# Bilinear interactions of forty embedded fields, then a three-layer perceptron

A Trainium2 kernel in raw Bass, and a series of changes to it. Each change is traced through the code, then its result is given.

Pool gathers the embedding rows of each two-field unit, PE transposes them into `t_ps` (the two hot units come from one-hot matmuls instead), and ACT copies them to `x` and, for units 12 to 19, to `x_quad`. In 50 rounds of four duos, PE multiplies `w` by `x` into three slots of `y_ps`, DVE multiplies by the second field into `prod`, and PE sums over partitions into `z_ps` two rounds later. In some quad rounds Pool first adds the high halves of `prod` onto the low ones, so that PE sums only two duos. ACT saves each block of eight rounds to `zT`, and three dense layers follow. Semaphores order everything: counts such as `y_ready`, `prod_ready`, `added` and `summed` pass work forward and give slots back.

## The inputs

The reference program's inputs, by name, type and shape:

~~~text
dense_ctx: float32 [512, 16]
ids: int32 [512, 40]
tbl_0: float32 [125000, 64]
tbl_1: float32 [12500, 64]
tbl_2: float32 [1000, 64]
tbl_3: float32 [1000, 64]
tbl_4: float32 [1000, 64]
tbl_5: float32 [125000, 64]
tbl_6: float32 [1250, 64]
tbl_7: float32 [12500, 64]
tbl_8: float32 [1250, 64]
tbl_9: float32 [12500, 64]
tbl_10: float32 [12500, 64]
tbl_11: float32 [125000, 64]
tbl_12: float32 [1000, 64]
tbl_13: float32 [12500, 64]
tbl_14: float32 [1250, 64]
tbl_15: float32 [12500, 64]
tbl_16: float32 [1250, 64]
tbl_17: float32 [1000, 64]
tbl_18: float32 [1250, 64]
tbl_19: float32 [1250, 64]
tbl_20: float32 [1250, 64]
tbl_21: float32 [1250, 64]
tbl_22: float32 [1250, 64]
tbl_23: float32 [1250, 64]
tbl_24: float32 [1000, 64]
tbl_25: float32 [1250, 64]
tbl_26: float32 [12500, 64]
tbl_27: float32 [1000, 64]
tbl_28: float32 [1000, 64]
tbl_29: float32 [1000, 64]
tbl_30: float32 [1250, 64]
tbl_31: float32 [1250, 64]
tbl_32: float32 [1000, 64]
tbl_33: float32 [1000, 64]
tbl_34: float32 [1000, 64]
tbl_35: float32 [1000, 64]
tbl_36: float32 [1000, 64]
tbl_37: float32 [1000, 64]
tbl_38: float32 [1250, 64]
tbl_39: float32 [1250, 64]
W_top1: float32 [796, 512]
b_top1: float32 [512]
W_top2: float32 [512, 256]
b_top2: float32 [256]
W_top3: float32 [256, 1]
L0_rec_W: float32 [780, 64, 64]
~~~

## The kernel

This version passes the check below.

~~~python
from contextlib import ExitStack
import concourse.bass as bass
from concourse import mybir
F32 = mybir.dt.float32
I32 = mybir.dt.int32
ALU = mybir.AluOpType
ACT = mybir.ActivationFunctionType
ROWS = 128
BANK = 512
FIELDS = 40
DIM = 64
BATCH = 512
DENSE = 16
CHUNKS = BATCH // ROWS
UNITS = FIELDS // 2
QUAD = 32
ROUND = 4
DUO_SLOTS = 3
PROD_ROUNDS = 4
PROD_SLOTS = PROD_ROUNDS * ROUND
LAG = 2
GATHER_SLOTS = 4
W_SLOTS = 8
PAIRED = 12
QUADS = (UNITS - PAIRED) // 2
BLOCK_ROUNDS = QUAD // 4
DENSE_AT = 104
GATHERS_A_ROUND = 2
def pair_index(i, j):
    return i * FIELDS - i * (i + 1) // 2 + (j - i - 1)
HOT_FIELDS = [2, 3, 4, 12]
HOT_UNITS = len(HOT_FIELDS) // 2
LANES = 125
HOT_SLOTS = 3
FIELD_ORDER = HOT_FIELDS + [f for f in range(FIELDS) if f not in HOT_FIELDS]
def fields_of(u):
    return FIELD_ORDER[2 * u], FIELD_ORDER[2 * u + 1]
class Plan:
    def __init__(self):
        pairs = []
        for u in range(PAIRED):
            pairs += [("pair", k, u) for k in range(u)]
            if u % 2:
                pairs.append(("own", u - 1, u))
        assert len(pairs) % ROUND == 0
        self.rounds = [pairs[i:i + ROUND] for i in range(0, len(pairs), ROUND)]
        self.quad_start = []
        inside = []
        for c in range(QUADS):
            u = PAIRED + 2 * c
            self.quad_start.append(len(self.rounds))
            inside += [("pair", u, u + 1), ("own", u, u + 1)]
            if len(inside) == ROUND:
                self.rounds.append(inside)
                inside = []
            for k in range(0, u, 2):
                self.rounds.append([("low", k, c), ("low", k + 1, c), ("high", k, c), ("high", k + 1, c)])
        assert not inside
        self.duos = [d for r in self.rounds for d in r]
        self.blocks = -(-len(self.rounds) // BLOCK_ROUNDS)
        self.tail_rows = 4 * (len(self.rounds) - BLOCK_ROUNDS * (self.blocks - 1))
        self.first_shared = self.quad_start[1] - 2
        self.added = [r for r in range(self.first_shared, len(self.rounds), 2) if self.is_quad(r)]
    def is_quad(self, r):
        return self.rounds[r][0][0] == "low"
    def first_round(self, u):
        if u >= PAIRED:
            return self.quad_start[(u - PAIRED) // 2]
        return next(d for d, duo in enumerate(self.duos) if u in duo[1:]) // ROUND
    def transposed_at(self, u):
        if u >= PAIRED:
            return ROUND * (self.first_round(u) - 2 + u % 2)
        return next(d for d, duo in enumerate(self.duos) if u in duo[1:])
    def tile_pairs(self, d, half):
        kind, k, c = self.duos[d]
        if kind == "own":
            a, b = fields_of(c if half else k)
            return ((b, a, slice(0, DIM)), None) if half else (None, (a, b, slice(0, DIM)))
        i = fields_of(k)[half]
        if kind == "pair":
            return tuple((i, j, slice(0, DIM)) for j in fields_of(c))
        part = slice(0, DIM // 2) if kind == "low" else slice(DIM // 2, DIM)
        u = PAIRED + 2 * c
        return tuple((i, j, part) for j in fields_of(u) + fields_of(u + 1))
    def place(self, d, half):
        r, n = divmod(d, ROUND)
        row = 4 * (r % BLOCK_ROUNDS)
        if not self.is_quad(r):
            row += 2 * (n // 2)
        return r // BLOCK_ROUNDS, 2 * (n % 2) + half, row
def dlrm_tower(nc, ids, hot_ids, lane_rows, tables, w1_in, w2_in, head_in, dense_in, w_in, identity, selector, out):
    plan = Plan()
    NBLK = plan.blocks
    H1 = w1_in.shape[2]
    H2 = w2_in.shape[2]
    M1, M2 = H1 // ROWS, H2 // ROWS
    TAIL_K = DENSE_AT + DENSE
    with ExitStack() as ctx:
        def sb(name, shape, dt=F32):
            return ctx.enter_context(nc.sbuf_tensor(name, shape, dt))
        def psum(name, shape):
            return ctx.enter_context(nc.psum_tensor(name, shape, F32))
        def sem(name):
            return ctx.enter_context(nc.semaphore(name))
        ids_sb = sb("ids_sb", [ROWS, CHUNKS, FIELDS], I32)
        ident = sb("ident", [ROWS, ROWS])
        select = sb("select", [ROWS, 2, 2 * QUAD])
        per_lane = lane_rows.shape[1]
        hot_ids_sb = sb("hot_ids_sb", [LANES, HOT_UNITS, 2, BATCH], I32)
        lane_rows_sb = sb("lane_rows_sb", [LANES, per_lane])
        hot_tables = sb("hot_tables", [LANES, HOT_UNITS, 2, per_lane * DIM])
        hot = sb("hot", [LANES, HOT_SLOTS, 2, BATCH])
        gathered = sb("gathered", [ROWS, GATHER_SLOTS, CHUNKS, 2 * DIM])
        x = sb("x", [ROWS, UNITS, BATCH])
        x_quad = sb("x_quad", [ROWS, 2 * QUADS, BATCH])
        w = sb("w", [ROWS, W_SLOTS, ROUND, ROWS])
        prod = sb("prod", [ROWS, PROD_SLOTS, 2, BATCH])
        zT = sb("zT", [ROWS, NBLK, BATCH])
        w1 = sb("w1", [ROWS, NBLK, H1])
        w2 = sb("w2", [ROWS, M1, H2])
        head = sb("head", [ROWS, M1 + 2 * M2])
        y_row = sb("y_row", [1, BATCH])
        h1 = [prod[:, m // 2, m % 2, :] for m in range(M1)]
        h2 = [prod[:, M1 // 2 + m // 2, m % 2, :] for m in range(M2)]
        b1, b2, w3 = head[:, 0:M1], head[:, M1:M1 + M2], head[:, M1 + M2:M1 + 2 * M2]
        y_ps = psum("y_ps", [ROWS, DUO_SLOTS, 2, BANK])
        z_ps = psum("z_ps", [ROWS, BANK])
        t_ps = psum("t_ps", [ROWS, BANK])
        h1_ps = [t_ps[:, :], y_ps[:, 0, 0, :], y_ps[:, 0, 1, :], y_ps[:, 1, 0, :]]
        h2_ps = [y_ps[:, 1, 1, :], y_ps[:, 2, 0, :]]
        out_ps = y_ps[0:1, 2, 1, :]
        assert M1 == len(h1_ps) and M2 == len(h2_ps)
        ids_loaded = sem("ids_loaded")
        ident_loaded = sem("ident_loaded")
        select_loaded = sem("select_loaded")
        head_loaded = sem("head_loaded")
        w1_loaded = sem("w1_loaded")
        dense_loaded = sem("dense_loaded")
        lane_rows_loaded = sem("lane_rows_loaded")
        hot_ids_loaded = [sem(f"hot_ids_loaded{u}") for u in range(HOT_UNITS)]
        hot_tables_loaded = [sem(f"hot_tables_loaded{u}") for u in range(HOT_UNITS)]
        hot_ready = sem("hot_ready")
        hot_used = sem("hot_used")
        w_loaded = [sem(f"w_loaded{s}") for s in range(W_SLOTS)]
        unit_gathered = [sem(f"unit_gathered{s}") for s in range(GATHER_SLOTS)]
        unit_transposed = sem("unit_transposed")
        x_ready = sem("x_ready")
        quad_ready = sem("quad_ready")
        y_ready = sem("y_ready")
        prod_ready = sem("prod_ready")
        added = [sem(f"added{s}") for s in range(2)]
        summed = sem("summed")
        z_saved = sem("z_saved")
        tail_saved = sem("tail_saved")
        h1_summed = sem("h1_summed")
        h1_ready = sem("h1_ready")
        h2_summed = sem("h2_summed")
        h2_ready = sem("h2_ready")
        out_summed = sem("out_summed")
        out_ready = sem("out_ready")
        out_stored = sem("out_stored")
        block = ctx.enter_context(nc.Block())
        @block.sync
        def _(sp):
            sp.dma_start(ids_sb[:, :, :], ids).then_inc(ids_loaded, 16)
            for u in range(HOT_UNITS):
                sp.dma_start(hot_ids_sb[:, u, :, :],
                             hot_ids[u:u + 1, :, :].broadcast_to([LANES, 2, BATCH])).then_inc(hot_ids_loaded[u], 16)
            sp.dma_start(ident[:, :], identity).then_inc(ident_loaded, 16)
            for r in range(len(plan.rounds)):
                slot = r % W_SLOTS
                if r == 2:
                    sp.wait_ge(x_ready, 1)
                if r >= W_SLOTS:
                    sp.wait_ge(y_ready, ROUND * (r - W_SLOTS + 1))
                sp.dma_start(w[:, slot, :, :], w_in[:, ROUND * r:ROUND * (r + 1), :]).then_inc(w_loaded[slot], 16)
            sp.wait_ge(out_ready, 1)
            sp.dma_start(out.rearrange("b o -> o b"), y_row[:, :]).then_inc(out_stored, 16)
            sp.wait_ge(out_stored, 16)
        @block.gpsimd
        def _(pool):
            pool.wait_ge(ids_loaded, 16)
            def gather(g):
                u, part = divmod(g, 2 * CHUNKS)
                s, c = divmod(part, CHUNKS)
                f = fields_of(u)[s]
                slot = u % GATHER_SLOTS
                if part == 0 and u >= HOT_UNITS + GATHER_SLOTS:
                    pool.wait_ge(unit_transposed, u - HOT_UNITS - GATHER_SLOTS + 1)
                nc.gpsimd.indirect_dma_start(
                    gathered[:, slot, c, s * DIM:(s + 1) * DIM], None, tables[f][:, :],
                    bass.IndirectOffsetOnAxis(ap=ids_sb[:, c, f:f + 1], axis=0),
                ).then_inc(unit_gathered[slot], 16)
            gathers = 2 * CHUNKS * UNITS
            g = 2 * CHUNKS * HOT_UNITS
            while g < 2 * CHUNKS * (PAIRED + 4):
                gather(g)
                g += 1
            for r in range(plan.first_shared, len(plan.rounds)):
                for _ in range(GATHERS_A_ROUND):
                    if g < gathers:
                        gather(g)
                        g += 1
                if r in plan.added:
                    for n in range(2):
                        low = (ROUND * r + n) % PROD_SLOTS
                        high = low + 2
                        pool.wait_ge(prod_ready, ROUND * r + n + 3)
                        pool.dma_start(prod[:, low, :, :], prod[:, high, :, :],
                                       accum_op=ALU.add).then_inc(added[plan.added.index(r) % 2], 16)
        @block.scalar
        def _(act):
            act.dma_start(lane_rows_sb[:, :], lane_rows).then_inc(lane_rows_loaded, 16)
            for u in range(HOT_UNITS):
                for s, f in enumerate(fields_of(u)):
                    act.dma_start(hot_tables[:, u, s, :],
                                  tables[f].rearrange("(p q) e -> p (q e)", q=per_lane)).then_inc(
                                      hot_tables_loaded[u], 16)
            act.dma_start(select[:, :, :], selector).then_inc(select_loaded, 16)
            act.dma_start(head[:, :], head_in).then_inc(head_loaded, 16)
            act.dma_start(zT[DENSE_AT:TAIL_K, NBLK - 1, :], dense_in).then_inc(dense_loaded, 16)
            def save_x(u):
                if u < HOT_UNITS:
                    act.wait_ge(hot_used, per_lane * (u + 1))
                else:
                    act.wait_ge(unit_transposed, u - HOT_UNITS + 1)
                nc.scalar.copy(x[:, u, :], t_ps[:, :]).then_inc(x_ready, 1)
                if u >= PAIRED:
                    act.wait_ge(x_ready, u + 1)
                    for s in range(2):
                        for h in range(2):
                            n = 2 * (u % 2) + s
                            last = nc.scalar.copy(x_quad[n * QUAD:(n + 1) * QUAD, u - PAIRED - u % 2 + h, :],
                                                  x[s * DIM + h * QUAD:s * DIM + (h + 1) * QUAD, u, :])
                    last.then_inc(quad_ready, 1)
            def save_z(b):
                act.wait_ge(summed, BLOCK_ROUNDS * (b + 1))
                nc.scalar.copy(zT[:, b, :], z_ps[:, :]).then_inc(z_saved, 1)
            for r in range(len(plan.rounds)):
                for d in range(ROUND * r, ROUND * (r + 1)):
                    for u in range(UNITS):
                        if plan.transposed_at(u) == d:
                            save_x(u)
                if r == 12:
                    act.dma_start(w1[:, :, :], w1_in).then_inc(w1_loaded, 16)
                    act.dma_start(w2[:, :, :], w2_in).then_inc(w1_loaded, 16)
                if (r - LAG) % BLOCK_ROUNDS == BLOCK_ROUNDS - 1 and r >= LAG:
                    save_z((r - LAG) // BLOCK_ROUNDS)
            act.wait_ge(summed, len(plan.rounds))
            nc.scalar.copy(zT[0:3 * QUAD, NBLK - 1, :], z_ps[0:3 * QUAD, :]).then_inc(z_saved, 1)
            act.wait_ge(head_loaded, 16)
            for m in range(M1):
                act.wait_ge(h1_summed, m + 1)
                nc.scalar.activation(h1[m], h1_ps[m], ACT.Relu, bias=b1[:, m:m + 1]).then_inc(h1_ready, 1)
            for m in range(M2):
                act.wait_ge(h2_summed, m + 1)
                nc.scalar.activation(h2[m], h2_ps[m], ACT.Relu, bias=b2[:, m:m + 1]).then_inc(h2_ready, 1)
            act.wait_ge(out_summed, 1)
            nc.scalar.copy(y_row[:, :], out_ps).then_inc(out_ready, 1)
        @block.vector
        def _(dve):
            dve.wait_ge(lane_rows_loaded, 16)
            for u in range(HOT_UNITS):
                dve.wait_ge(hot_ids_loaded[u], 16)
                for q in range(per_lane):
                    n = per_lane * u + q
                    if n >= HOT_SLOTS:
                        dve.wait_ge(hot_used, n - HOT_SLOTS + 1)
                    nc.vector.tensor_scalar(hot[:, n % HOT_SLOTS, :, :], hot_ids_sb[:, u, :, :],
                                            lane_rows_sb[:, q:q + 1], None, ALU.is_equal).then_inc(hot_ready, 1)
            have = {"x": 0, "quads": 0}
            for d, (kind, k, c) in enumerate(plan.duos):
                r = d // ROUND
                if kind in ("low", "high"):
                    if c >= have["quads"]:
                        have["quads"] = c + 1
                        dve.wait_ge(quad_ready, 2 * have["quads"])
                    n = 2 * c if kind == "low" else 2 * c + 1
                    factor = x_quad[:, n:n + 1, :].broadcast_to([ROWS, 2, BATCH])
                else:
                    if c >= have["x"]:
                        have["x"] = c + 1
                        dve.wait_ge(x_ready, have["x"])
                    if kind == "own":
                        factor = x[:, k:k + 2, :]
                    else:
                        factor = x[:, c:c + 1, :].broadcast_to([ROWS, 2, BATCH])
                dve.wait_ge(y_ready, d + 1)
                if d % ROUND == 0 and r >= PROD_ROUNDS:
                    dve.wait_ge(summed, r - PROD_ROUNDS + 1)
                nc.vector.tensor_tensor(prod[:, d % PROD_SLOTS, :, :], y_ps[:, d % DUO_SLOTS, :, :], factor,
                                        ALU.mult).then_inc(prod_ready, 1)
            dve.wait_ge(summed, len(plan.rounds))
            nc.vector.tensor_copy(zT[3 * QUAD:3 * QUAD + plan.tail_rows, NBLK - 1, :],
                                  z_ps[3 * QUAD:3 * QUAD + plan.tail_rows, :]).then_inc(tail_saved, 1)
        @block.tensor
        def _(pe):
            def pick_unit(u):
                pe.wait_ge(hot_tables_loaded[u], 32)
                if u:
                    pe.wait_ge(x_ready, u)
                for q in range(per_lane):
                    n = per_lane * u + q
                    pe.wait_ge(hot_ready, n + 1)
                    for s in range(2):
                        last = nc.tensor.matmul(t_ps[s * DIM:(s + 1) * DIM, :],
                                                hot_tables[:, u, s, q * DIM:(q + 1) * DIM],
                                                hot[:, n % HOT_SLOTS, s, :], start=q == 0, stop=q == per_lane - 1)
                    last.then_inc(hot_used, 1)
            def transpose_unit(u):
                turn = (u - HOT_UNITS) // GATHER_SLOTS + 1
                pe.wait_ge(unit_gathered[u % GATHER_SLOTS], 16 * 2 * CHUNKS * turn)
                pe.wait_ge(x_ready, u)
                for c in range(CHUNKS):
                    last = nc.tensor.transpose(t_ps[:, c * ROWS:(c + 1) * ROWS],
                                               gathered[:, u % GATHER_SLOTS, c, :], ident[:, :])
                last.then_inc(unit_transposed, 1)
            have = {"x": 0}
            def interact(d):
                kind, k, c = plan.duos[d]
                r = d // ROUND
                if d % ROUND == 0:
                    pe.wait_ge(w_loaded[r % W_SLOTS], 16 * (r // W_SLOTS + 1))
                need = (c if kind == "own" else k) + 1
                if need > have["x"]:
                    pe.wait_ge(x_ready, need)
                    have["x"] = need
                if d >= DUO_SLOTS:
                    pe.wait_ge(prod_ready, d - DUO_SLOTS + 1)
                for half in range(2):
                    rows = slice(half * DIM, half * DIM + DIM)
                    u = k + half if kind == "own" else k
                    last = nc.tensor.matmul(y_ps[:, d % DUO_SLOTS, half, :], w[rows, r % W_SLOTS, d % ROUND, :],
                                            x[rows, u, :], start=True, stop=True)
                last.then_inc(y_ready, 1)
            def sum_round(r):
                b, _, row = plan.place(ROUND * r, 0)
                quad = plan.is_quad(r)
                if row == 0 and b:
                    pe.wait_ge(z_saved, b)
                closes = row == QUAD - 4 or r == len(plan.rounds) - 1
                if r in plan.added:
                    turn, slot = divmod(plan.added.index(r), 2)
                    pe.wait_ge(added[slot], 32 * (turn + 1))
                    duos = range(ROUND * r, ROUND * r + 2)
                else:
                    pe.wait_ge(prod_ready, ROUND * (r + 1))
                    duos = range(ROUND * r, ROUND * (r + 1))
                for d in duos:
                    for half in range(2):
                        _, q, row = plan.place(d, half)
                        last = nc.tensor.matmul(z_ps[q * QUAD:(q + 1) * QUAD, :],
                                                select[:, 1 if quad else 0, QUAD - row:2 * QUAD - row],
                                                prod[:, d % PROD_SLOTS, half, :],
                                                start=(r % BLOCK_ROUNDS == 0 and d < ROUND * r + 2),
                                                stop=closes and d >= duos[-1] - 1)
                last.then_inc(summed, 1)
            def layer1(m, blocks):
                for b in blocks:
                    rows = slice(0, TAIL_K if b == NBLK - 1 else ROWS)
                    last = nc.tensor.matmul(h1_ps[m], w1[rows, b, m * ROWS:(m + 1) * ROWS], zT[rows, b, :],
                                            start=(b == 0), stop=(b == NBLK - 1))
                return last
            pe.wait_ge(ident_loaded, 16)
            for r in range(len(plan.rounds)):
                for d in range(ROUND * r, ROUND * (r + 1)):
                    for u in range(UNITS):
                        if plan.transposed_at(u) == d:
                            if u < HOT_UNITS:
                                pick_unit(u)
                            else:
                                transpose_unit(u)
                    interact(d)
                if r == LAG:
                    pe.wait_ge(select_loaded, 16)
                if r >= LAG:
                    sum_round(r - LAG)
            sum_round(len(plan.rounds) - LAG)
            pe.wait_ge(w1_loaded, 32)
            pe.wait_ge(z_saved, NBLK - 1)
            layer1(0, range(NBLK - 1))
            for r in range(len(plan.rounds) - LAG + 1, len(plan.rounds)):
                sum_round(r)
            for m in range(1, M1):
                layer1(m, range(NBLK - 1))
            pe.wait_ge(dense_loaded, 16)
            pe.wait_ge(z_saved, NBLK)
            pe.wait_ge(tail_saved, 1)
            for m in range(M1):
                layer1(m, [NBLK - 1]).then_inc(h1_summed, 1)
            for m in range(M2):
                for k in range(M1):
                    if m == 0:
                        pe.wait_ge(h1_ready, k + 1)
                    last = nc.tensor.matmul(h2_ps[m], w2[:, k, m * ROWS:(m + 1) * ROWS], h1[k],
                                            start=(k == 0), stop=(k == M1 - 1))
                last.then_inc(h2_summed, 1)
            pe.wait_ge(head_loaded, 16)
            for k in range(M2):
                pe.wait_ge(h2_ready, k + 1)
                last = nc.tensor.matmul(out_ps, w3[:, k:k + 1], h2[k], start=(k == 0), stop=(k == M2 - 1))
            last.then_inc(out_summed, 1)
def kernel(**inputs):
    import numpy as np
    import concourse.bacc as bacc
    from concourse.bass_utils import run_bass_kernel_spmd
    plan = Plan()
    identity = np.eye(ROWS, dtype=np.float32)
    selector = np.zeros((ROWS, 2, 2 * QUAD), np.float32)
    for e in range(ROWS):
        selector[e, 0, QUAD + e // DIM] = 1.0
        selector[e, 1, QUAD + e // QUAD] = 1.0
    W = np.asarray(inputs["L0_rec_W"])
    w_rows = np.zeros((ROWS, len(plan.duos), ROWS), np.float32)
    W_top1 = np.asarray(inputs["W_top1"])
    w1_rows = np.zeros((ROWS, plan.blocks, W_top1.shape[1]), np.float32)
    for d in range(len(plan.duos)):
        for half in range(2):
            b, q, row = plan.place(d, half)
            for side, pair in enumerate(plan.tile_pairs(d, half)):
                if pair is None:
                    continue
                i, j, part = pair
                p = pair_index(min(i, j), max(i, j))
                n = part.stop - part.start
                w_rows[half * DIM:(half + 1) * DIM, d, side * n:(side + 1) * n] = (W[p] if i < j else W[p].T)[:, part]
                w1_rows[q * QUAD + row + side, b] = W_top1[p]
    pairs = FIELDS * (FIELDS - 1) // 2
    w1_rows[DENSE_AT:DENSE_AT + DENSE, plan.blocks - 1] = W_top1[pairs:]
    def by_rows(a):
        a = np.asarray(a)
        return a.reshape(-1, ROWS, a.shape[-1] if a.ndim > 1 else 1).transpose(1, 0, 2)
    w2_rows = by_rows(inputs["W_top2"])
    head = np.concatenate([by_rows(inputs[n])[:, :, 0] for n in ("b_top1", "b_top2", "W_top3")], axis=1)
    nc = bacc.Bacc("TRN2", target_bir_lowering=False, num_devices=1)
    arrays = {}
    def given(name, array):
        array = np.ascontiguousarray(array)
        arrays[name] = array
        return nc.dram_tensor(name, array.shape, mybir.dt.from_np(array.dtype), kind="ExternalInput").ap()
    hot_rows = inputs[f"tbl_{HOT_FIELDS[0]}"].shape[0]
    lane_rows = np.arange(hot_rows, dtype=np.float32).reshape(LANES, -1)
    hot_ids = np.asarray(inputs["ids"])[:, HOT_FIELDS].T.reshape(HOT_UNITS, 2, BATCH)
    tables = [given(f"in_tbl_{f}", inputs[f"tbl_{f}"]) for f in range(FIELDS)]
    ids = given("ids_rows", np.asarray(inputs["ids"]).reshape(CHUNKS, ROWS, FIELDS).transpose(1, 0, 2))
    out = nc.dram_tensor("out_0", (BATCH, 1), F32, kind="ExternalOutput").ap()
    dlrm_tower(nc, ids, given("hot_ids", hot_ids), given("lane_rows", lane_rows), tables, given("w1_rows", w1_rows), given("w2_rows", w2_rows), given("head_rows", head),
               given("dense_rows", np.asarray(inputs["dense_ctx"]).T), given("w_rows", w_rows),
               given("identity", identity), given("selector", selector), out)
    r = run_bass_kernel_spmd(nc, [arrays], core_ids=[0])
    return r.results[0]["out_0"]
~~~

## The check

Each version is built for the chip and then run in the instruction-level simulator with its race detector on. The run must end, and the outputs must be finite and agree with the reference within bounds. A version can fail by a data race (a PSUM bank conflict among them), a semaphore race, a deadlock, NaN or inf, wrong values, a read of memory that it has not written, or a refusal by the build. The simulator fills memory that was never written with NaN and refuses most reads of bytes that still belong to an earlier tile.

## Change 1, to the kernel above

~~~diff
--- before.py
+++ after.py
@@ -60,7 +60,12 @@
         self.blocks = -(-len(self.rounds) // BLOCK_ROUNDS)
         self.tail_rows = 4 * (len(self.rounds) - BLOCK_ROUNDS * (self.blocks - 1))
         self.first_shared = self.quad_start[1] - 2
-        self.added = [r for r in range(self.first_shared, len(self.rounds), 2) if self.is_quad(r)]
+        left = CHUNKS * 2 * (UNITS - PAIRED - 4)
+        self.added = []
+        for r in range(self.first_shared, len(self.rounds)):
+            left -= GATHERS_A_ROUND
+            if self.is_quad(r) and (left <= 0 or r % 2 == 0):
+                self.added.append(r)
     def is_quad(self, r):
         return self.rounds[r][0][0] == "low"
     def first_round(self, u):
@@ -148,7 +153,7 @@
         quad_ready = sem("quad_ready")
         y_ready = sem("y_ready")
         prod_ready = sem("prod_ready")
-        added = [sem(f"added{s}") for s in range(2)]
+        added = sem("added")
         summed = sem("summed")
         z_saved = sem("z_saved")
         tail_saved = sem("tail_saved")
@@ -207,7 +212,7 @@
                         high = low + 2
                         pool.wait_ge(prod_ready, ROUND * r + n + 3)
                         pool.dma_start(prod[:, low, :, :], prod[:, high, :, :],
-                                       accum_op=ALU.add).then_inc(added[plan.added.index(r) % 2], 16)
+                                       accum_op=ALU.add).then_inc(added, 16)
         @block.scalar
         def _(act):
             act.dma_start(lane_rows_sb[:, :], lane_rows).then_inc(lane_rows_loaded, 16)
@@ -340,8 +345,7 @@
                     pe.wait_ge(z_saved, b)
                 closes = row == QUAD - 4 or r == len(plan.rounds) - 1
                 if r in plan.added:
-                    turn, slot = divmod(plan.added.index(r), 2)
-                    pe.wait_ge(added[slot], 32 * (turn + 1))
+                    pe.wait_ge(added, 32 * (plan.added.index(r) + 1))
                     duos = range(ROUND * r, ROUND * r + 2)
                 else:
                     pe.wait_ge(prod_ready, ROUND * (r + 1))
~~~

The change puts more quad rounds into `plan.added` and has all accumulating DMAs increment one semaphore, `added`, which `sum_round` awaits at `32 * (plan.added.index(r) + 1)`. Two things are to be checked: whether that count on `added` can be reached only after both accumulates of round r have landed, and whether no `prod` slot is rewritten while an accumulate still uses it.

The new list begins 22, 26, 28, so round 26 is entry 1 and `sum_round(26)` waits for `added` at 64. PE runs it at the end of loop turn 28, after `interact(114)`. Pool issues round 28's first accumulate once `prod_ready` reaches 4·28 + 3 = 115. The multiplies behind that count need `y_ready` at 115, which `interact(114)` gives, and `summed` at 25, which `sum_round(24)` gives. Round 28's accumulate can therefore be in flight beside round 26's, with nothing placing it after PE's wait for 64.

Each of Pool's accumulating DMAs here raises `added` by sixteen single steps, one per engine. The Trainium skill, "DMA: Bandwidth & Descriptors", states that when two DMAs in flight share a semaphore, early completions of the later one fill the count of the earlier. So 64 can be reached while part of round 26 has not landed.

A `prod` slot is rewritten four rounds later, under `dve.wait_ge(summed, r - PROD_ROUNDS + 1)`. That `summed` comes from matmuls released by the ambiguous count, so neither the sums nor the slot reuse is ordered after the accumulate.

Verdict: it fails with a semaphore race.

Result: the version failed with a semaphore race.

~~~text
SemaphoreRace: Pool (I-554) increments semaphore 130:added from 64 to 80 and is not ordered after PE (I-2062)'s wait for it >= 64, which can be met by Pool (I-538) (incremented it to 48), Pool (I-540) (incremented it to 64) and also by Pool (I-540) (incremented it to 64) and this update: on hardware the wait may pass after either.
~~~

## Change 2, to the kernel above

~~~diff
--- before.py
+++ after.py
@@ -148,7 +148,7 @@
         quad_ready = sem("quad_ready")
         y_ready = sem("y_ready")
         prod_ready = sem("prod_ready")
-        added = [sem(f"added{s}") for s in range(2)]
+        added = sem("added")
         summed = sem("summed")
         z_saved = sem("z_saved")
         tail_saved = sem("tail_saved")
@@ -206,8 +206,8 @@
                         low = (ROUND * r + n) % PROD_SLOTS
                         high = low + 2
                         pool.wait_ge(prod_ready, ROUND * r + n + 3)
-                        pool.dma_start(prod[:, low, :, :], prod[:, high, :, :],
-                                       accum_op=ALU.add).then_inc(added[plan.added.index(r) % 2], 16)
+                        nc.gpsimd.tensor_tensor(prod[:, low, :, :], prod[:, low, :, :], prod[:, high, :, :],
+                                                ALU.add).then_inc(added, 1)
         @block.scalar
         def _(act):
             act.dma_start(lane_rows_sb[:, :], lane_rows).then_inc(lane_rows_loaded, 16)
@@ -340,8 +340,7 @@
                     pe.wait_ge(z_saved, b)
                 closes = row == QUAD - 4 or r == len(plan.rounds) - 1
                 if r in plan.added:
-                    turn, slot = divmod(plan.added.index(r), 2)
-                    pe.wait_ge(added[slot], 32 * (turn + 1))
+                    pe.wait_ge(added, 2 * (plan.added.index(r) + 1))
                     duos = range(ROUND * r, ROUND * r + 2)
                 else:
                     pe.wait_ge(prod_ready, ROUND * (r + 1))
~~~

The change replaces the accumulating DMA on `prod` with Pool's in-place `tensor_tensor` and counts its completions by one on a single semaphore, `added`. Two things are to be checked: whether the wait on `prod_ready` covers the multiplies that write both the low and the high slot, and whether `2 * (plan.added.index(r) + 1)` on `added` implies that both additions of round r have finished.

For addition n of round r the operands are slots `(ROUND * r + n) % PROD_SLOTS` and that plus 2, holding duos 4r + n and 4r + n + 2. Pool waits for `prod_ready` at 4r + n + 3. DVE is a strict FIFO and counts one per duo, so the count is reached by the multiply of duo 4r + n + 2, after the one of duo 4r + n. Both operands are written when the addition starts.

Each addition increments `added` by 1 on completion. Each Q7 core works through Pool's instructions in order, and an instruction completes only when all eight cores have finished, so the k-th increment always belongs to the k-th addition. Pool and `sum_round` both walk `plan.added` upwards, 12 rounds with two additions each. The count `2 * (plan.added.index(r) + 1)` is therefore reached by the second addition of round r.

PE then reads only the two low slots. DVE rewrites the round's slots four rounds later, after `summed` shows that `sum_round(r)` has finished, so the in-place writes meet no other access.

Verdict: it passes the check.

Result: the version passed the check.

## Change 3, on top of change 2

~~~diff
--- before.py
+++ after.py
@@ -60,7 +60,12 @@
         self.blocks = -(-len(self.rounds) // BLOCK_ROUNDS)
         self.tail_rows = 4 * (len(self.rounds) - BLOCK_ROUNDS * (self.blocks - 1))
         self.first_shared = self.quad_start[1] - 2
-        self.added = [r for r in range(self.first_shared, len(self.rounds), 2) if self.is_quad(r)]
+        left = CHUNKS * 2 * (UNITS - PAIRED - 4)
+        self.added = []
+        for r in range(self.first_shared, len(self.rounds)):
+            left -= GATHERS_A_ROUND
+            if self.is_quad(r) and (left <= 0 or r % 2 == 0):
+                self.added.append(r)
     def is_quad(self, r):
         return self.rounds[r][0][0] == "low"
     def first_round(self, u):
~~~

The change rebuilds `plan.added` so that it takes even quad rounds while gathers remain and every quad round afterwards. Two things are to be checked: whether Pool and `sum_round` go through the longer list in the same order, so that each count on `added` belongs to its round, and whether the waits on `unit_transposed`, `prod_ready`, `added` and `summed` form no cycle.

`left` starts at 4·2·4 = 32 and falls by 2 a round, reaching 0 at round 37. The list becomes 22, 26, 28, 30, 32, 34, 36 to 39 and 41 to 49, which is 19 rounds. Pool walks r upwards and issues two additions for each member; PE calls `sum_round` with r rising and takes the position from `plan.added.index(r)`. Pool's completions come in queue order, so the count 2(i + 1) belongs to entry i.

Pool's additions of round r need `prod_ready` at 4r + 4. Those multiplies need `interact` of round r, in PE's turn r, and `summed` at r − 3. `sum_round(r)` itself comes in turn r + 2, or after the loop for rounds 48 and 49, so each wait on this path points to an earlier turn or an earlier round.

The gathers of units 16 to 19 fill Pool turns 22 to 37. Their waits on `unit_transposed` concern units 12 to 15, transposed in PE turns 16, 17, 22 and 23, ahead of the first wait on `added` in turn 24. Unit 19, transposed in turn 39, is gathered in turns 34 to 37, the last of it behind additions of rounds through 36, which need nothing past PE's turn 36. No cycle forms.

Verdict: it passes the check.

Result: the version passed the check.

## Change 4, on top of change 3

~~~diff
--- before.py
+++ after.py
@@ -190,6 +190,9 @@
                 s, c = divmod(part, CHUNKS)
                 f = fields_of(u)[s]
                 slot = u % GATHER_SLOTS
+                if part == 0 and u > HOT_UNITS:
+                    before = (u - 1 - HOT_UNITS) // GATHER_SLOTS + 1
+                    pool.wait_ge(unit_gathered[(u - 1) % GATHER_SLOTS], 16 * 2 * CHUNKS * before)
                 if part == 0 and u >= HOT_UNITS + GATHER_SLOTS:
                     pool.wait_ge(unit_transposed, u - HOT_UNITS - GATHER_SLOTS + 1)
                 nc.gpsimd.indirect_dma_start(
~~~

The change makes Pool wait, before a unit's first gather, until the previous unit's gathers have completed on `unit_gathered`. Two things are to be checked: whether `16 * 2 * CHUNKS * before` is the exact total that the previous unit's slot of `unit_gathered` reaches, and whether Pool, held there, still reaches the additions for which `sum_round` waits on `added`.

`unit_gathered` has four semaphores, and unit u uses number u % 4. Unit 2 is the first on number 2, unit 6 the second, so unit v fills its semaphore for the ((v − 2) // 4 + 1)-th time. With v = u − 1 that is `before`. Each of eight gathers adds 16, which gives 128 a turn, and 16·2·4·`before` is the total after unit u − 1. The next unit on that semaphore is u + 3, issued later in the same Pool program. The threshold needs all eight gathers and nothing beyond them.

Inside the round loop the new wait stands before the first gathers of units 16 to 19, in turns 22, 26, 30 and 34, ahead of that turn's additions. It asks only for DMAs that Pool has already issued, and a DMA in flight waits on no semaphore. So Pool always passes it.

The next wait, on `unit_transposed`, concerns units 12 to 15, which PE transposes in turns 16, 17, 22 and 23. PE's first wait on `added` comes at the end of turn 24, so Pool reaches every addition that PE awaits.

Verdict: it passes the check.

Result: the version passed the check.

## Change 5, on top of change 3

~~~diff
--- before.py
+++ after.py
@@ -40,16 +40,20 @@
         pairs = []
         for u in range(PAIRED):
             pairs += [("pair", k, u) for k in range(u)]
-            if u % 2:
-                pairs.append(("own", u - 1, u))
-        assert len(pairs) % ROUND == 0
-        self.rounds = [pairs[i:i + ROUND] for i in range(0, len(pairs), ROUND)]
+            if u % 4 == 3:
+                pairs.append(("four", u - 3, u))
+        full = len(pairs) // ROUND
+        self.rounds = [pairs[i * ROUND:(i + 1) * ROUND] for i in range(full)]
         self.quad_start = []
-        inside = []
+        inside = pairs[full * ROUND:]
         for c in range(QUADS):
             u = PAIRED + 2 * c
             self.quad_start.append(len(self.rounds))
-            inside += [("pair", u, u + 1), ("own", u, u + 1)]
+            inside.append(("pair", u, u + 1))
+            if c == QUADS - 1:
+                inside += [("own", u - 2, u - 1), ("own", u, u + 1)]
+            elif u % 4 == 2 and u + 2 < UNITS:
+                inside.append(("four", u - 2, u + 1))
             if len(inside) == ROUND:
                 self.rounds.append(inside)
                 inside = []
@@ -81,6 +85,9 @@
         if kind == "own":
             a, b = fields_of(c if half else k)
             return ((b, a, slice(0, DIM)), None) if half else (None, (a, b, slice(0, DIM)))
+        if kind == "four":
+            upper, lower = fields_of(k + 2 * half), fields_of(k + 2 * half + 1)
+            return (lower[1], lower[0], slice(0, DIM)), (upper[0], upper[1], slice(0, DIM))
         i = fields_of(k)[half]
         if kind == "pair":
             return tuple((i, j, slice(0, DIM)) for j in fields_of(c))
@@ -190,6 +197,9 @@
                 s, c = divmod(part, CHUNKS)
                 f = fields_of(u)[s]
                 slot = u % GATHER_SLOTS
+                if part == 0 and u > HOT_UNITS:
+                    before = (u - 1 - HOT_UNITS) // GATHER_SLOTS + 1
+                    pool.wait_ge(unit_gathered[(u - 1) % GATHER_SLOTS], 16 * 2 * CHUNKS * before)
                 if part == 0 and u >= HOT_UNITS + GATHER_SLOTS:
                     pool.wait_ge(unit_transposed, u - HOT_UNITS - GATHER_SLOTS + 1)
                 nc.gpsimd.indirect_dma_start(
@@ -251,6 +261,8 @@
                     act.dma_start(w2[:, :, :], w2_in).then_inc(w1_loaded, 16)
                 if (r - LAG) % BLOCK_ROUNDS == BLOCK_ROUNDS - 1 and r >= LAG:
                     save_z((r - LAG) // BLOCK_ROUNDS)
+            if (len(plan.rounds) - LAG) // BLOCK_ROUNDS < NBLK - 1:
+                save_z(NBLK - 2)
             act.wait_ge(summed, len(plan.rounds))
             nc.scalar.copy(zT[0:3 * QUAD, NBLK - 1, :], z_ps[0:3 * QUAD, :]).then_inc(z_saved, 1)
             act.wait_ge(head_loaded, 16)
@@ -288,11 +300,17 @@
                         dve.wait_ge(x_ready, have["x"])
                     if kind == "own":
                         factor = x[:, k:k + 2, :]
-                    else:
+                    elif kind == "pair":
                         factor = x[:, c:c + 1, :].broadcast_to([ROWS, 2, BATCH])
                 dve.wait_ge(y_ready, d + 1)
                 if d % ROUND == 0 and r >= PROD_ROUNDS:
                     dve.wait_ge(summed, r - PROD_ROUNDS + 1)
+                if kind == "four":
+                    nc.vector.tensor_tensor(prod[0:DIM, d % PROD_SLOTS, :, :], y_ps[0:DIM, d % DUO_SLOTS, :, :],
+                                            x[0:DIM, k + 1:k + 4:2, :], ALU.mult)
+                    nc.vector.tensor_tensor(prod[DIM:ROWS, d % PROD_SLOTS, :, :], y_ps[DIM:ROWS, d % DUO_SLOTS, :, :],
+                                            x[DIM:ROWS, k:k + 3:2, :], ALU.mult).then_inc(prod_ready, 1)
+                    continue
                 nc.vector.tensor_tensor(prod[:, d % PROD_SLOTS, :, :], y_ps[:, d % DUO_SLOTS, :, :], factor,
                                         ALU.mult).then_inc(prod_ready, 1)
             dve.wait_ge(summed, len(plan.rounds))
@@ -326,12 +344,22 @@
                 r = d // ROUND
                 if d % ROUND == 0:
                     pe.wait_ge(w_loaded[r % W_SLOTS], 16 * (r // W_SLOTS + 1))
-                need = (c if kind == "own" else k) + 1
+                need = (c if kind in ("own", "four") else k) + 1
                 if need > have["x"]:
                     pe.wait_ge(x_ready, need)
                     have["x"] = need
                 if d >= DUO_SLOTS:
                     pe.wait_ge(prod_ready, d - DUO_SLOTS + 1)
+                if kind == "four":
+                    for half in range(2):
+                        for side in range(2):
+                            rows = slice((1 - side) * DIM, (2 - side) * DIM)
+                            last = nc.tensor.matmul(
+                                y_ps[side * DIM:(side + 1) * DIM, d % DUO_SLOTS, half, :],
+                                w[rows, r % W_SLOTS, d % ROUND, half * DIM:(half + 1) * DIM],
+                                x[rows, k + 2 * half + 1 - side, :], start=True, stop=True)
+                    last.then_inc(y_ready, 1)
+                    return
                 for half in range(2):
                     rows = slice(half * DIM, half * DIM + DIM)
                     u = k + half if kind == "own" else k
@@ -427,7 +455,8 @@
                 i, j, part = pair
                 p = pair_index(min(i, j), max(i, j))
                 n = part.stop - part.start
-                w_rows[half * DIM:(half + 1) * DIM, d, side * n:(side + 1) * n] = (W[p] if i < j else W[p].T)[:, part]
+                rows, at = (1 - side, half) if plan.duos[d][0] == "four" else (half, side)
+                w_rows[rows * DIM:(rows + 1) * DIM, d, at * n:(at + 1) * n] = (W[p] if i < j else W[p].T)[:, part]
                 w1_rows[q * QUAD + row + side, b] = W_top1[p]
     pairs = FIELDS * (FIELDS - 1) // 2
     w1_rows[DENSE_AT:DENSE_AT + DENSE, plan.blocks - 1] = W_top1[pairs:]
~~~

The change packs four own-unit products into a new duo kind, "four", which shortens the round list, and adds a late `save_z` and a Pool wait between units. Two things are to be checked: whether every row of `zT[:, NBLK - 1, :]` that `layer1` reads is written under the new `plan.tail_rows`, and whether `prod_ready` for a "four" duo implies that both half-partition multiplies are done.

The paired part now has 66 pairs and 3 "four" duos, 69 in all: 17 full rounds and one duo carried over. The quads give 6, then 1 + 7, then 8, then 1 + 9 rounds, so there are 49 rounds. `blocks` stays 7 and `tail_rows` becomes 4·(49 − 48) = 4. In the last block of `zT`, ACT writes rows 0 to 95, DVE writes `3 * QUAD:3 * QUAD + plan.tail_rows`, rows 96 to 99, and the dense DMA writes rows 104 to 119. `layer1` reads rows 0 to `TAIL_K` = 120. Rows 100 to 103 have no writer.

For a "four" duo two multiplies cover partitions 0 to 63 and 64 to 127, and only the second carries `then_inc(prod_ready, 1)`. DVE is a strict FIFO, so that count follows both; this place holds.

All waits before the last block's matmul can be met, including `save_z(NBLK - 2)`, which runs because 47 // 8 = 5 is below 6. PE then reads four rows of memory never written. Their `w1` rows are zero, but zero times NaN is NaN.

Verdict: it reads memory that it has not written, or goes out of bounds.

Result: the version read memory that it had not written, or went out of bounds.

~~~text
RuntimeError: Attempt to read data for sbuf tensor zT (id: 18) accessed memory that's partially uninitialized
~~~

## Change 6, on top of change 2

~~~diff
--- before.py
+++ after.py
@@ -16,11 +16,11 @@
 QUAD = 32
 ROUND = 4
 DUO_SLOTS = 3
-PROD_ROUNDS = 4
+PROD_ROUNDS = 5
 PROD_SLOTS = PROD_ROUNDS * ROUND
-LAG = 2
+LAG = 3
 GATHER_SLOTS = 4
-W_SLOTS = 8
+W_SLOTS = 6
 PAIRED = 12
 QUADS = (UNITS - PAIRED) // 2
 BLOCK_ROUNDS = QUAD // 4
@@ -60,7 +60,19 @@
         self.blocks = -(-len(self.rounds) // BLOCK_ROUNDS)
         self.tail_rows = 4 * (len(self.rounds) - BLOCK_ROUNDS * (self.blocks - 1))
         self.first_shared = self.quad_start[1] - 2
-        self.added = [r for r in range(self.first_shared, len(self.rounds), 2) if self.is_quad(r)]
+        self.added_by_pool = []
+        self.added_by_dma = []
+        shared = CHUNKS * 2 * (UNITS - PAIRED - 4) // GATHERS_A_ROUND
+        for r in range(self.first_shared, len(self.rounds) - 2):
+            if not self.is_quad(r):
+                continue
+            if r < self.first_shared + shared:
+                if r % 3:
+                    self.added_by_dma.append(r)
+            elif r % 2:
+                self.added_by_dma.append(r)
+            else:
+                self.added_by_pool.append(r)
     def is_quad(self, r):
         return self.rounds[r][0][0] == "low"
     def first_round(self, u):
@@ -109,10 +121,10 @@
         hot_ids_sb = sb("hot_ids_sb", [LANES, HOT_UNITS, 2, BATCH], I32)
         lane_rows_sb = sb("lane_rows_sb", [LANES, per_lane])
         hot_tables = sb("hot_tables", [LANES, HOT_UNITS, 2, per_lane * DIM])
-        hot = sb("hot", [LANES, HOT_SLOTS, 2, BATCH])
         gathered = sb("gathered", [ROWS, GATHER_SLOTS, CHUNKS, 2 * DIM])
         x = sb("x", [ROWS, UNITS, BATCH])
         x_quad = sb("x_quad", [ROWS, 2 * QUADS, BATCH])
+        hot = x_quad[0:LANES, 2 * (QUADS - HOT_SLOTS):2 * QUADS, :]
         w = sb("w", [ROWS, W_SLOTS, ROUND, ROWS])
         prod = sb("prod", [ROWS, PROD_SLOTS, 2, BATCH])
         zT = sb("zT", [ROWS, NBLK, BATCH])
@@ -149,6 +161,7 @@
         y_ready = sem("y_ready")
         prod_ready = sem("prod_ready")
         added = sem("added")
+        dma_added = [sem(f"dma_added{s}") for s in range(PROD_ROUNDS)]
         summed = sem("summed")
         z_saved = sem("z_saved")
         tail_saved = sem("tail_saved")
@@ -201,13 +214,16 @@
                     if g < gathers:
                         gather(g)
                         g += 1
-                if r in plan.added:
-                    for n in range(2):
-                        low = (ROUND * r + n) % PROD_SLOTS
-                        high = low + 2
+                for n in range(2):
+                    low = prod[:, (ROUND * r + n) % PROD_SLOTS, :, :]
+                    high = prod[:, (ROUND * r + n) % PROD_SLOTS + 2, :, :]
+                    if r in plan.added_by_pool:
                         pool.wait_ge(prod_ready, ROUND * r + n + 3)
-                        nc.gpsimd.tensor_tensor(prod[:, low, :, :], prod[:, low, :, :], prod[:, high, :, :],
-                                                ALU.add).then_inc(added, 1)
+                        nc.gpsimd.tensor_tensor(low, low, high, ALU.add).then_inc(added, 1)
+                    elif r in plan.added_by_dma:
+                        turn = plan.added_by_dma.index(r)
+                        pool.wait_ge(prod_ready, ROUND * r + n + 3)
+                        pool.dma_start(low, high, accum_op=ALU.add).then_inc(dma_added[turn % PROD_ROUNDS], 16)
         @block.scalar
         def _(act):
             act.dma_start(lane_rows_sb[:, :], lane_rows).then_inc(lane_rows_loaded, 16)
@@ -246,6 +262,8 @@
                     act.dma_start(w2[:, :, :], w2_in).then_inc(w1_loaded, 16)
                 if (r - LAG) % BLOCK_ROUNDS == BLOCK_ROUNDS - 1 and r >= LAG:
                     save_z((r - LAG) // BLOCK_ROUNDS)
+            if (len(plan.rounds) - 1 - LAG) // BLOCK_ROUNDS < NBLK - 1:
+                save_z(NBLK - 2)
             act.wait_ge(summed, len(plan.rounds))
             nc.scalar.copy(zT[0:3 * QUAD, NBLK - 1, :], z_ps[0:3 * QUAD, :]).then_inc(z_saved, 1)
             act.wait_ge(head_loaded, 16)
@@ -266,7 +284,7 @@
                     n = per_lane * u + q
                     if n >= HOT_SLOTS:
                         dve.wait_ge(hot_used, n - HOT_SLOTS + 1)
-                    nc.vector.tensor_scalar(hot[:, n % HOT_SLOTS, :, :], hot_ids_sb[:, u, :, :],
+                    nc.vector.tensor_scalar(hot[:, 2 * (n % HOT_SLOTS):2 * (n % HOT_SLOTS) + 2, :], hot_ids_sb[:, u, :, :],
                                             lane_rows_sb[:, q:q + 1], None, ALU.is_equal).then_inc(hot_ready, 1)
             have = {"x": 0, "quads": 0}
             for d, (kind, k, c) in enumerate(plan.duos):
@@ -305,10 +323,12 @@
                     for s in range(2):
                         last = nc.tensor.matmul(t_ps[s * DIM:(s + 1) * DIM, :],
                                                 hot_tables[:, u, s, q * DIM:(q + 1) * DIM],
-                                                hot[:, n % HOT_SLOTS, s, :], start=q == 0, stop=q == per_lane - 1)
+                                                hot[:, 2 * (n % HOT_SLOTS) + s, :], start=q == 0, stop=q == per_lane - 1)
                     last.then_inc(hot_used, 1)
             def transpose_unit(u):
                 turn = (u - HOT_UNITS) // GATHER_SLOTS + 1
+                if u == HOT_UNITS:
+                    pe.wait_ge(ident_loaded, 16)
                 pe.wait_ge(unit_gathered[u % GATHER_SLOTS], 16 * 2 * CHUNKS * turn)
                 pe.wait_ge(x_ready, u)
                 for c in range(CHUNKS):
@@ -339,8 +359,12 @@
                 if row == 0 and b:
                     pe.wait_ge(z_saved, b)
                 closes = row == QUAD - 4 or r == len(plan.rounds) - 1
-                if r in plan.added:
-                    pe.wait_ge(added, 2 * (plan.added.index(r) + 1))
+                if r in plan.added_by_pool:
+                    pe.wait_ge(added, 2 * (plan.added_by_pool.index(r) + 1))
+                    duos = range(ROUND * r, ROUND * r + 2)
+                elif r in plan.added_by_dma:
+                    turn, slot = divmod(plan.added_by_dma.index(r), PROD_ROUNDS)
+                    pe.wait_ge(dma_added[slot], 32 * (turn + 1))
                     duos = range(ROUND * r, ROUND * r + 2)
                 else:
                     pe.wait_ge(prod_ready, ROUND * (r + 1))
@@ -360,7 +384,6 @@
                     last = nc.tensor.matmul(h1_ps[m], w1[rows, b, m * ROWS:(m + 1) * ROWS], zT[rows, b, :],
                                             start=(b == 0), stop=(b == NBLK - 1))
                 return last
-            pe.wait_ge(ident_loaded, 16)
             for r in range(len(plan.rounds)):
                 for d in range(ROUND * r, ROUND * (r + 1)):
                     for u in range(UNITS):
~~~

The change deepens `prod` and `LAG`, shrinks `w`, places `hot` inside `x_quad`, splits additions between Pool and DMA, and moves the `ident_loaded` wait into `transpose_unit`. Two things are to be checked: whether every use of `hot` ends before `save_x` writes the same bytes of `x_quad`, and whether each count on `added` and `dma_added` implies that its own round's additions are complete.

`hot` is `x_quad[0:LANES, 2:8, :]`, six columns for three slots of two. `save_x` first writes column 2 for unit 14, after `unit_transposed` at 13. PE raises that count behind `pick_unit(0)` and `pick_unit(1)`, and matmuls complete in program order, so every read of `hot` is over. Each read waited on `hot_ready`, so DVE's writes are over too. Space balances: `prod` gains 16,384 bytes, `w` gives up 4,096 and `hot` 12,288.

The DMA list is 22, 23, 25, 26, 28, 29, 31, 32, 34, 35, 37, 39, 41, 43, 45, 47. Entries i and i + 5 share a semaphore and lie at least five rounds apart. Round R's multiplies wait for `summed` at R − 4, hence for `sum_round(R - 5)`, so one round at a time uses each semaphore and 32 a turn is exact. Pool's rounds 38, 42, 44, 46 complete in queue order, two counts each.

With `LAG` 3 the ACT loop saves blocks 0 to 4. Then 46 // 8 = 5 < 6 calls `save_z(5)`, which PE awaits after `sum_round(47)`. The first transpose, unit 2, carries the `ident_loaded` wait.

Verdict: it passes the check.

Result: the version passed the check.

## Change 7, on top of change 6

~~~diff
--- before.py
+++ after.py
@@ -327,8 +327,6 @@
                     last.then_inc(hot_used, 1)
             def transpose_unit(u):
                 turn = (u - HOT_UNITS) // GATHER_SLOTS + 1
-                if u == HOT_UNITS:
-                    pe.wait_ge(ident_loaded, 16)
                 pe.wait_ge(unit_gathered[u % GATHER_SLOTS], 16 * 2 * CHUNKS * turn)
                 pe.wait_ge(x_ready, u)
                 for c in range(CHUNKS):
~~~

The change removes PE's only wait on `ident_loaded`, which stood in `transpose_unit` ahead of the first transpose. Two things are to be checked: whether some remaining wait orders the DMA into `ident` before the first `nc.tensor.transpose` reads it, and whether the remaining waits on `unit_gathered` and `x_ready` cover the other operands of that transpose, `gathered` and `t_ps`.

SP issues the `ident` DMA and then the `w` DMA of round 0 on one queue. Both have 128 rows as the slowest dimension on each side, so both run on all 16 engines. The Trainium skill, "DMA: Bandwidth & Descriptors", states that a semaphore increment is a strongly ordered write, landing only after every earlier write of that engine. When `w_loaded[0]` reaches 16, each engine has therefore finished its share of `ident`.

PE takes that wait in `interact(0)`. The duos start with the pair of units 0 and 1 and their own duo, so unit 2 first appears in duo 2, and `transpose_unit(2)` follows `interact(0)` and `interact(1)`. Every later transpose comes behind it in PE's program. The first read of `ident` is ordered after its load.

For the other operands, `unit_gathered[2]` at 16·2·4·1 = 128 needs all eight gathers of unit 2, so `gathered` is complete. `pe.wait_ge(x_ready, u)` with u = 2 needs ACT's copies of units 0 and 1 out of `t_ps`, so the bank is free when the transposes overwrite it.

Verdict: it passes the check.

Result: the version passed the check.
